# A change to a kernel

A Trainium2 kernel in Tile. Each change is traced through the code before it is run; then its result is given, and at the end why.

## The inputs

The reference program's inputs, by name, type and shape:

~~~text
x: float32 [64, 128, 128]
ctx_768: float32 [64, 77, 96]
L0_xattn_w_q: float32 [128, 1024]
L0_xattn_w_kv: float32 [96, 2048]
L0_xattn_w_out: float32 [1024, 128]
L0_xattn_b_out: float32 [128]
L0_ffn_router_w: float32 [8, 128]
L0_ffn_w1: float32 [8, 176, 128]
L0_ffn_w2: float32 [8, 128, 176]
L0_ffn_w3: float32 [8, 176, 128]
L0_ffn_sw1: float32 [176, 128]
L0_ffn_sw2: float32 [128, 176]
L0_ffn_sw3: float32 [176, 128]
~~~

## The kernel

This version passes the check below.

~~~python
from contextlib import ExitStack
import concourse.bass as bass
import concourse.tile as tile
from concourse import mybir
from concourse._compat import with_exitstack
from concourse.masks import make_identity
F32 = mybir.dt.float32
BF16 = mybir.dt.bfloat16
I32 = mybir.dt.int32
AF = mybir.ActivationFunctionType
ALU = mybir.AluOpType
AX = mybir.AxisListType
B, NQ, D = 64, 128, 128
NKV, DC = 77, 96
KP = 96
NH, HD = 16, 64
INNER = NH * HD
NT = NH * KP // 128
E, I = 8, 176
IR = I - 128
HI = 64 + IR
W1, W3, WR, W2F, W2R, WALL = 0, 128, 256, 256 + HI, 384 + HI, 512 + HI
G = 4
NG = B // G
SETS = (7, 5, 3)
QUAD = 4
def n_quads(n):
    return -(-(2 * n * G * NQ // 128 + E - 1) // QUAD)
T = G * NQ
TK = G * NKV
EPS = 1e-5
AHEAD = 2
NAT = 3
NHR = 3
NX1 = 3
DW = D + 2
NOWHERE = 1e6
LEAST = 2.0**-126
SCALE = HD ** -0.5
@with_exitstack
def xattn_moe_kernel(
    ctx: ExitStack,
    tc: tile.TileContext,
    x: bass.AP,
    ctxT: bass.AP,
    wqT: bass.AP,
    wkT: bass.AP,
    wvT: bass.AP,
    w_out: bass.AP,
    b_out: bass.AP,
    rwT: bass.AP,
    wx: bass.AP,
    wsh: bass.AP,
    out: bass.AP,
):
    nc = tc.nc
    PSUM = bass.MemoryType.PSUM
    const = ctx.enter_context(tc.tile_pool(name="const", bufs=1))
    grp = ctx.enter_context(tc.tile_pool(name="grp", bufs=2))
    dram = ctx.enter_context(tc.tile_pool(name="dram", bufs=1, space=bass.MemoryType.DRAM))
    small = ctx.enter_context(tc.tile_pool(name="small", bufs=3))
    ps_s = ctx.enter_context(tc.tile_pool(name="ps_s", bufs=1, space=PSUM))
    ps_g = ctx.enter_context(tc.tile_pool(name="ps_g", bufs=6, space=PSUM))
    fold = tc.alloc_tile_pool(name="fold", bufs=1)
    wqT_sb = fold.tile([HD, NH, D], F32, name="wqT_sb")
    wkT_sb = fold.tile([HD, NH, DC], F32, name="wkT_sb")
    wvT_sb = fold.tile([HD, NH, DC], F32, name="wvT_sb")
    wo_sb = fold.tile([HD, NH, D], F32, name="wo_sb")
    nc.sync.dma_start(out=wkT_sb, in_=wkT.rearrange("(h p) d -> p h d", p=HD))
    nc.scalar.dma_start(out=wqT_sb, in_=wqT.rearrange("(h p) d -> p h d", p=HD))
    def load_inputs(g):
        xg = grp.tile([128, G, D], F32, tag="xg", name=f"xg_{g}", bufs=2)
        nc.sync.dma_start(out=xg, in_=x[g * G : (g + 1) * G].rearrange("b t d -> t b d"))
        cT = grp.tile([DC, G, KP], F32, tag="cT", name=f"cT_{g}", bufs=3)
        nc.sync.dma_start(out=cT, in_=ctxT[:, g * G : (g + 1) * G, :])
        return xg, cT
    inputs = {0: load_inputs(0)}
    nc.scalar.dma_start(out=wvT_sb, in_=wvT.rearrange("(h p) d -> p h d", p=HD))
    nc.sync.dma_start(out=wo_sb, in_=w_out.rearrange("(h p) d -> p h d", p=HD))
    bo_sb = const.tile([128, D], F32, name="bo_sb")
    rw_sb = const.tile([D, E], F32, name="rw_sb")
    wsh_sb = const.tile([128, WALL], F32, name="wsh_sb")
    nc.scalar.dma_start(out=bo_sb, in_=b_out.rearrange("(o d) -> o d", o=1).broadcast_to([128, D]))
    nc.sync.dma_start(out=rw_sb, in_=rwT)
    nc.sync.dma_start(out=wsh_sb, in_=wsh)
    ident = const.tile([128, 128], F32, name="ident")
    make_identity(nc, ident)
    mhalf = const.tile([128, G], F32, name="mhalf")
    nc.gpsimd.memset(mhalf, -0.5)
    ats = []
    for i in range(NAT):
        a = const.tile([128, 8, KP], F32, name=f"at_{i}")
        nc.gpsimd.memset(a, 0.0)
        ats.append(a)
    most = max(SETS)
    rows = most * T + 128
    nb = QUAD * n_quads(most)
    rank = const.tile([128, G, E], F32, name="rank")
    upto = const.tile([128, E, E], F32, name="upto")
    first_row = const.tile([128, E], F32, name="first_row")
    block_no = const.tile([128, nb], F32, name="block_no")
    block_row = const.tile([128, nb], F32, name="block_row")
    ones = const.tile([128, 128], BF16, name="ones")
    before = const.tile([128, 128], BF16, name="before")
    dest = const.tile([128, most, 2 * G], F32, name="dest")
    spare = const.tile([128, nb], F32, name="spare")
    hrs = [const.tile([128, T], F32, name=f"hr_{i}") for i in range(NHR)]
    nobody = const.tile([128, DW], F32, name="nobody")
    def iota(to, pattern, base, step):
        nc.gpsimd.iota(to, pattern, base=base, channel_multiplier=step, allow_small_or_imprecise_dtypes=True)
    def more_constants():
        for e in range(E):
            nc.gpsimd.memset(rank[:, :, e : e + 1], float(E - e))
        nc.gpsimd.memset(upto, 0.0)
        for e in range(E):
            nc.gpsimd.memset(upto[:, e, : e + 1], 1.0)
            nc.gpsimd.memset(first_row[:, e : e + 1], float(e * rows))
        iota(block_no, [[1, nb]], 0, 0)
        iota(block_row, [[128, nb]], 0, 0)
        nc.gpsimd.memset(ones, 1.0)
        nc.gpsimd.affine_select(before, ones, [[1, 128]], ALU.is_gt, 0.0, base=0, channel_multiplier=-1)
        iota(dest, [[2 * T, most], [1, 2 * G]], 0, 2 * G)
        iota(spare, [[128, nb]], most * 2 * T, 1)
        for h in hrs:
            nc.gpsimd.memset(h, 0.0)
        nc.gpsimd.memset(nobody, 0.0)
        nc.gpsimd.memset(nobody[:, D : D + 1], NOWHERE)
        for to in sent:
            nc.sync.dma_start(out=to[E * rows :, :], in_=nobody)
    sent = [dram.tile([E * rows + 128, DW], F32, name=f"sent_{i}") for i in range(len(SETS))]
    answers = [dram.tile([most * 2 * T + nb * 128, D], F32, name=f"answers_{i}") for i in range(len(SETS))]
    parked = [dram.tile([128, G, D], F32, name=f"parked_{g}") for g in range(NG)]
    wkq_sb = const.tile([DC, NH, D], F32, name="wkq_sb")
    wvo_sb = const.tile([DC, NH, D], F32, name="wvo_sb")
    def bank(name, p=128):
        return ps_g.tile([128, 512], F32, tag="g", name=name)[:p]
    def fold_weights(dst, left, right, name):
        for q in range(NH // 4):
            pw = bank(f"{name}_{q}", DC)
            for k in range(4):
                h = 4 * q + k
                nc.tensor.matmul(pw[:, k * D : (k + 1) * D], left[:, h, :], right[:, h, :], start=True, stop=True)
            to = dst[:, 4 * q : 4 * q + 4, :].rearrange("p h d -> p (h d)")
            if q % 2 == 0:
                nc.scalar.copy(to, pw)
            else:
                nc.vector.tensor_copy(to, pw)
    fold_weights(wkq_sb, wkT_sb, wqT_sb, "pwq")
    fold_weights(wvo_sb, wvT_sb, wo_sb, "pwv")
    fold.release()
    bat = ctx.enter_context(tc.tile_pool(name="bat", bufs=2))
    ffn = ctx.enter_context(tc.tile_pool(name="ffn", bufs=2))
    per_set = ctx.enter_context(tc.tile_pool(name="per_set", bufs=2))
    class Norm:
        def __init__(self, name, src):
            self.name, self.src = name, src
        def stats(self):
            st = small.tile([128, G, 6], F32, tag="st", name=f"st_{self.name}")
            self.mv = small.tile([128, G, 2], F32, tag="mv", name=f"mv_{self.name}")
            for b in range(G):
                nc.vector.bn_stats(st[:, b, :], self.src[:, b, :])
            for b in range(G):
                nc.vector.bn_aggr(self.mv[:, b, :], st[:, b, :])
            ve = small.tile([128, G], F32, tag="ve", name=f"ve_{self.name}")
            nc.vector.tensor_scalar(ve, self.mv[:, :, 1], EPS, None, ALU.add)
            self.rs = small.tile([128, G], F32, tag="rs", name=f"rs_{self.name}")
            nc.gpsimd.tensor_tensor(self.rs, ve, mhalf, ALU.pow)
        def scale(self, to):
            self.to = to
            shift = small.tile([128, G], F32, tag="shift", name=f"shift_{self.name}")
            nc.vector.scalar_tensor_tensor(shift, self.mv[:, :, 0], -1.0, self.rs, ALU.mult, ALU.mult)
            for b in range(G):
                nc.scalar.activation(
                    to[:, b, :],
                    self.src[:, b, :],
                    AF.Identity,
                    scale=self.rs[:, b : b + 1],
                    bias=shift[:, b : b + 1],
                )
        def transposed(self, tag):
            pt = bank(f"pxT_{self.name}")
            for b in range(G):
                nc.tensor.transpose(pt[:, b * 128 : (b + 1) * 128], self.to[:, b, :], ident)
            xT = grp.tile([D, T], F32, tag=tag, name=f"{tag}_{self.name}")
            nc.scalar.copy(xT, pt)
            return xT
    def over_keys(a):
        return a.rearrange("p r (j o) -> p r j o", o=1).broadcast_to([128, 2, 4, NKV])
    class Attention:
        def __init__(self, g):
            self.g = g
            self.xg, self.cT = inputs.pop(g)
            self.norm = Norm(f"a{g}", self.xg)
            self.kx = grp.tile([D, NH, TK], F32, tag="kx", name=f"kx_{g}")
            self.vo, self.aT, self.at = {}, {}, {}
        def normed(self):
            xn = grp.tile([128, G, D], F32, tag="xn", name=f"xn_{self.g}", bufs=1)
            self.norm.scale(xn)
        def transpose(self):
            self.xnT = self.norm.transposed("xnT")
        def residual(self):
            self.x1 = grp.tile([128, G, D], F32, tag="x1", name=f"x1_{self.g}", bufs=NX1)
            nc.gpsimd.tensor_tensor(
                self.x1, self.xg, bo_sb.rearrange("p (o d) -> p o d", o=1).broadcast_to([128, G, D]), ALU.add
            )
        def keys(self, h):
            pk = bank(f"pk_{self.g}_{h}")
            nc.tensor.matmul(
                pk[:, :TK].rearrange("p (b k) -> p b k", k=NKV),
                wkq_sb[:, h, :],
                self.cT[:, :, :NKV],
                start=True,
                stop=True,
            )
            nc.scalar.copy(self.kx[:, h, :], pk[:, :TK])
        def scores(self, b, t):
            n = f"{self.g}_{b}_{t}"
            ts, ks = slice(b * NQ, (b + 1) * NQ), slice(b * NKV, (b + 1) * NKV)
            ps = ps_s.tile([128, 2, 512], F32, tag="s", name=f"ps_{n}")
            for r in range(2):
                h = 8 * t + 4 * r
                nc.tensor.matmul(
                    ps[:, r, : 4 * NKV].rearrange("p (j k) -> p j k", k=NKV),
                    self.xnT[:, ts],
                    self.kx[:, h : h + 4, ks],
                    start=True,
                    stop=True,
                )
            sc = ps[:, :, : 4 * NKV].rearrange("p r (j k) -> p r j k", k=NKV)
            mx = small.tile([128, 2, 4], F32, tag="mx", name=f"mx_{n}")
            nc.vector.tensor_reduce(mx, sc, AX.X, ALU.max)
            full = ats[(2 * (self.g * G + b) + t) % NAT]
            at = full.rearrange("p (r j) k -> p r j k", r=2)[:, :, :, :NKV]
            nc.vector.tensor_tensor(at, sc, over_keys(mx), ALU.subtract)
            self.at[b, t] = full
        def exps(self, b, t):
            at = self.at[b, t].rearrange("p (r j) k -> p r j k", r=2)[:, :, :, :NKV]
            nc.scalar.activation(at, at, AF.Exp, scale=SCALE)
        def weights(self, b, t):
            n = f"{self.g}_{b}_{t}"
            at = self.at[b, t].rearrange("p (r j) k -> p r j k", r=2)[:, :, :, :NKV]
            sm = small.tile([128, 2, 4], F32, tag="sm", name=f"sm_{n}")
            nc.vector.tensor_reduce(sm, at, AX.X, ALU.add)
            ri = small.tile([128, 2, 4], F32, tag="ri", name=f"ri_{n}")
            nc.vector.reciprocal(ri, sm)
            nc.gpsimd.tensor_tensor(at, at, over_keys(ri), ALU.mult)
        def values(self, b):
            self.vo[b] = vo = bat.tile([128, NT, D], F32, tag="vo", name=f"vo_{self.g}_{b}")
            for i in range(3):
                pv = bank(f"pv_{self.g}_{b}_{i}")
                for r in range(4):
                    h, k = divmod(4 * i + r, 3)
                    nc.tensor.matmul(
                        pv[r * 32 : (r + 1) * 32],
                        self.cT[:, b, 32 * k : 32 * (k + 1)],
                        wvo_sb[:, h::4, :],
                        start=True,
                        stop=True,
                    )
                dst = vo[:, i::3, :]
                src = pv.rearrange("p (m d) -> p m d", d=D)
                nc.scalar.copy(dst, src)
        def transposes(self, b, t):
            n = f"{self.g}_{b}_{t}"
            if t == 0:
                self.aT[b] = bat.tile([128, NT, NQ], F32, tag="aT", name=f"aT_{self.g}_{b}")
            aT = self.aT[b]
            keys = self.at.pop((b, t)).rearrange("p h k -> p (h k)")
            for i, m in enumerate((4, 2)):
                pa = bank(f"pa_{n}_{i}")
                for j in range(m):
                    c = 512 * i + 128 * j
                    nc.tensor.transpose(pa[:, j * NQ : (j + 1) * NQ], keys[:, c : c + 128], ident)
                dst = aT[:, 6 * t + 4 * i : 6 * t + 4 * i + m, :].rearrange("p m q -> p (m q)")
                nc.scalar.copy(dst, pa[:, : m * NQ])
        def out(self, b):
            vo, aT = self.vo.pop(b), self.aT.pop(b)
            py = bank(f"py_{self.g}_{b}")
            for m in range(NT):
                nc.tensor.matmul(py[:, :D], aT[:, m, :], vo[:, m, :], start=(m == 0), stop=(m == NT - 1))
            nc.vector.tensor_tensor(self.x1[:, b, :], py[:, :D], self.x1[:, b, :], ALU.add)
    def wide(a, shape):
        return a.rearrange("p (b o) -> p b o", o=1).broadcast_to(shape)
    def tops(a, shape):
        return a.rearrange("p (o e) -> p o e", o=1).broadcast_to(shape)
    class Set:
        def __init__(self, i, start):
            self.i, self.start, self.n = i, start, SETS[i]
            self.quads = n_quads(self.n)
            self.count = None
            self.scatters = []
            self.answered = []
    hr_no = [0]
    def gated(name, up):
        p1 = bank(f"p1_{name}")
        up(p1, W1, 128)
        p3 = bank(f"p3_{name}")
        up(p3, W3, 128)
        a = ffn.tile([128, T], F32, tag="a", name=f"a_{name}")
        nc.scalar.activation(a, p1, AF.Tanh, scale=0.5)
        u = ffn.tile([128, T], F32, tag="u", name=f"u_{name}")
        nc.vector.scalar_tensor_tensor(u, a, 1.0, p1, ALU.add, ALU.mult)
        h = ffn.tile([128, T], F32, tag="h", name=f"h_{name}", bufs=3)
        nc.vector.tensor_tensor(h, u, p3, ALU.mult)
        return h
    def gated_rest(name, up):
        pr = bank(f"ph_{name}")
        up(pr, WR, HI)
        a = ffn.tile([128, T], F32, tag="a", name=f"ar_{name}")
        nc.scalar.activation(a[:IR], pr[:IR], AF.Tanh, scale=0.5)
        u = ffn.tile([128, T], F32, tag="u", name=f"ur_{name}")
        nc.vector.scalar_tensor_tensor(u[64:HI], a[:IR], 1.0, pr[:IR], ALU.add, ALU.mult)
        hr = hrs[hr_no[0] % NHR]
        hr_no[0] += 1
        nc.vector.tensor_tensor(hr[:IR], u[64:HI], pr[64:HI], ALU.mult)
        return hr
    class Router:
        def __init__(self, g, st, x1):
            self.g, self.st, self.x1 = g, st, x1
            self.j = g - st.start if st else None
            self.norm = Norm(f"f{g}", x1)
        def t3(self, tag):
            return small.tile([128, G, E], F32, tag=tag, name=f"{tag}_{self.g}", bufs=1)
        def t2(self, tag):
            return small.tile([128, G], F32, tag=tag, name=f"{tag}_{self.g}", bufs=1)
        def stats(self):
            self.norm.stats()
        def normed(self):
            self.pay = grp.tile([128, 2, G, DW], F32, tag="pay", name=f"pay_{self.g}", bufs=1)
            self.norm.scale(self.pay[:, 0, :, :D])
        def transpose(self):
            self.x2T = self.norm.transposed("x2T")
            nc.scalar.copy(self.pay[:, 1, :, :D], self.pay[:, 0, :, :D])
        def logits(self):
            pl = bank(f"pl_{self.g}")
            for b in range(G):
                nc.tensor.matmul(
                    pl[:, b * E : (b + 1) * E], self.x2T[:, b * NQ : (b + 1) * NQ], rw_sb, start=True, stop=True
                )
            self.lg = lg = self.t3("lg")
            nc.vector.tensor_copy(lg.rearrange("p b e -> p (b e)"), pl[:, : G * E])
            m = self.t2("gm")
            nc.vector.tensor_reduce(m, lg, AX.X, ALU.max)
            self.sc = sc = self.t3("gsc")
            nc.vector.tensor_tensor(sc, lg, wide(m, sc.shape), ALU.subtract)
            nc.scalar.activation(sc, sc, AF.Exp)
        def first_max(self, src, k):
            mk = self.t2(f"gm{k}")
            nc.vector.tensor_reduce(mk, src, AX.X, ALU.max)
            eq = self.t3(f"geq{k}")
            nc.vector.tensor_tensor(eq, src, wide(mk, src.shape), ALU.is_equal)
            nc.vector.tensor_tensor(eq, eq, rank, ALU.mult)
            ik = self.t2(f"gi{k}")
            nc.vector.tensor_reduce(ik, eq, AX.X, ALU.max)
            nc.vector.tensor_tensor(self.oh[:, k], eq, wide(ik, src.shape), ALU.is_equal)
        def choose(self):
            sc = self.sc
            s = self.t2("gs")
            nc.vector.tensor_reduce(s, sc, AX.X, ALU.add)
            ri = self.t2("gri")
            nc.vector.reciprocal(ri, s)
            nc.vector.tensor_tensor(sc, sc, wide(ri, sc.shape), ALU.mult)
            nc.vector.scalar_tensor_tensor(sc, sc, LEAST, sc, ALU.is_ge, ALU.mult)
            self.oh = small.tile([128, 2, G, E], F32, tag="oh", name=f"oh_{self.g}", bufs=1)
            self.first_max(sc, 0)
        def choose_second(self):
            rest = self.t3("grest")
            nc.vector.scalar_tensor_tensor(rest, self.oh[:, 0], -2.0, self.sc, ALU.mult, ALU.add)
            self.first_max(rest, 1)
        def place(self):
            st, g, j, oh = self.st, self.g, self.j, self.oh
            sel = small.tile([128, G, E], BF16, tag="sel", name=f"sel_{g}", bufs=2)
            nc.vector.tensor_tensor(sel, oh[:, 0], oh[:, 1], ALU.add)
            pr = bank(f"pr_{g}")[:, : G * E]
            nc.tensor.matmul(pr, before, sel.rearrange("p b e -> p (b e)"), start=True, stop=False)
            if j:
                nc.tensor.matmul(
                    pr.rearrange("p (b e) -> p b e", e=E), ones, tops(st.count, [128, G, E]), start=False, stop=False
                )
            for k in range(1, G):
                nc.tensor.matmul(
                    pr[:, k * E :],
                    ones,
                    sel[:, : G - k, :].rearrange("p b e -> p (b e)"),
                    start=False,
                    stop=(k == G - 1),
                )
            at = self.t3("place")
            nc.vector.tensor_tensor(
                at, pr.rearrange("p (b e) -> p b e", e=E), tops(first_row, [128, G, E]), ALU.add
            )
            pos = small.tile([128, 2 * G], F32, tag="pos", name=f"pos_{g}", bufs=1)
            for src, to, by in ((at, pos, 1.0), (self.lg, self.pay[:, :, :, D + 1].rearrange("p c b -> p c b"), 0.5)):
                m = small.tile([128, 2, G, E], F32, tag="picked", name=f"picked_{g}", bufs=2)
                for k in range(2):
                    nc.vector.scalar_tensor_tensor(m[:, k], oh[:, k], by, src, ALU.mult, ALU.mult)
                if to is pos:
                    nc.vector.tensor_reduce(pos, m.rearrange("p c b e -> p (c b) e"), AX.X, ALU.add)
                else:
                    nc.vector.tensor_reduce(to, m, AX.X, ALU.add)
            self.row = small.tile([128, 2 * G], I32, tag="row", name=f"row_{g}", bufs=2)
            nc.vector.tensor_copy(self.row, pos)
            nc.vector.tensor_copy(
                self.pay[:, :, :, D], dest[:, j, :].rearrange("p (c b) -> p c b", c=2)
            )
            count = small.tile([128, E], BF16, tag="count", name=f"count_{g}", bufs=2)
            part = small.tile([128, E], F32, tag="part", name=f"part_{g}", bufs=1)
            nc.vector.tensor_reduce(part, sel.rearrange("p b e -> p e b"), AX.X, ALU.add)
            if j:
                nc.vector.tensor_tensor(count, part, st.count, ALU.add)
            else:
                nc.vector.tensor_copy(count, part)
            st.count = count
        def send(self, c, b):
            st = self.st
            i = c * G + b
            ins = nc.gpsimd.indirect_dma_start(
                out=sent[st.i],
                out_offset=bass.IndirectOffsetOnAxis(ap=self.row[:, i : i + 1], axis=0),
                in_=self.pay[:, c, b, :],
                in_offset=None,
            )
            for other in st.scatters:
                tc.declare_no_dep(ins.ins, other.ins, reason="rows of their own")
            st.scatters.append(ins)
        def up(self, to, c, m):
            nc.tensor.matmul(to[:m], wsh_sb[:, c : c + m], self.x2T, start=True, stop=True)
        def shared_up(self):
            self.h = gated(f"s{self.g}", self.up)
        def shared_rest(self):
            self.hr = gated_rest(f"s{self.g}", self.up)
        def shared_down(self):
            py = bank(f"pf_{self.g}")
            for b in range(G):
                ts = slice(b * NQ, (b + 1) * NQ)
                nc.tensor.matmul(py[:, ts], self.h[:, ts], wsh_sb[:, W2F:W2R], start=True, stop=False)
                nc.tensor.matmul(py[:, ts], self.hr[:, ts], wsh_sb[:, W2R:], start=False, stop=True)
            x1f = self.x1.rearrange("p b d -> p (b d)")
            nc.vector.scalar_tensor_tensor(x1f, py, 0.5, x1f, ALU.mult, ALU.add)
        def park(self):
            nc.sync.dma_start(out=parked[self.g], in_=self.x1)
    class Dense(Router):
        def __init__(self, g, st, x1):
            super().__init__(g, st, x1)
            self.w, self.he, self.hre = {}, {}, {}
        def gates(self):
            sel = self.t3("place")
            nc.vector.tensor_tensor(sel, self.oh[:, 0], self.oh[:, 1], ALU.add)
            self.gate = self.t3("gate")
            nc.vector.scalar_tensor_tensor(self.gate, self.lg, 0.5, sel, ALU.mult, ALU.mult)
        def load(self, e):
            self.w[e] = ffn.tile([128, WALL], F32, tag="w", name=f"w_d{e}", bufs=3 * QUAD)
            nc.sync.dma_start(out=self.w[e], in_=wx[e * 128 : (e + 1) * 128, :])
        def up_of(self, e):
            def up(to, c, m):
                nc.tensor.matmul(to[:m], self.w[e][:, c : c + m], self.x2T, start=True, stop=True)
            return up
        def first(self, e):
            self.he[e] = gated(f"d{e}", self.up_of(e))
        def rest(self, e):
            self.hre[e] = gated_rest(f"d{e}", self.up_of(e))
        def down(self, e):
            py = bank(f"pd_{e}")
            for b in range(G):
                ts = slice(b * NQ, (b + 1) * NQ)
                nc.tensor.matmul(py[:, ts], self.he[e][:, ts], self.w[e][:, W2F:W2R], start=True, stop=False)
                nc.tensor.matmul(py[:, ts], self.hre[e][:, ts], self.w[e][:, W2R:], start=False, stop=True)
            for b in range(G):
                nc.vector.scalar_tensor_tensor(
                    self.x1[:, b, :],
                    py[:, b * NQ : (b + 1) * NQ],
                    self.gate[:, b, e : e + 1],
                    self.x1[:, b, :],
                    ALU.mult,
                    ALU.add,
                )
                if e == E - 1:
                    nc.sync.dma_start(out=out[self.g * G + b], in_=self.x1[:, b, :])
    def values(a, most):
        return nc.values_load_multi_w_load_instructions(
            a,
            engines=[mybir.EngineType.SP],
            min_val=0,
            max_val=most,
            skip_runtime_bounds_check_because="counts and tables lie in this range whatever the inputs",
        )[1]
    def tables(st):
        n = st.i
        nq = QUAD * st.quads
        pc = bank(f"pc_{n}")[:, :E]
        nc.tensor.matmul(pc, ones, st.count, start=True, stop=True)
        def t(tag, *shape):
            return small.tile([128, *shape], F32, tag=tag, name=f"{tag}_{n}", bufs=1)
        cnt = t("cnt", E)
        nc.vector.tensor_copy(cnt, pc)
        end = small.tile([128, E], I32, tag="end", name=f"end_{n}", bufs=1)
        nc.vector.tensor_tensor(end, cnt, first_row, ALU.add)
        ends = values(end[0:1, : E // 2], E * rows - 128) + values(end[0:1, E // 2 :], E * rows - 128)
        for r0 in ends:
            ins = nc.sync.dma_start(out=sent[n][bass.ds(r0, 128), :], in_=nobody)
            for other in st.scatters:
                tc.declare_no_dep(ins.ins, other.ins, reason="rows of their own")
            st.scatters.append(ins)
        nj = st.n * G
        c1 = t("c1", E, nj)
        nc.vector.tensor_tensor(c1, wide(cnt, c1.shape), tops(block_row[:, :nj], c1.shape), ALU.is_gt)
        blocks = t("blocks", E)
        nc.vector.tensor_reduce(blocks, c1, AX.X, ALU.add)
        c2 = t("c2", E, E)
        nc.vector.tensor_tensor(c2, upto, tops(blocks, c2.shape), ALU.mult)
        last = t("last", E)
        nc.vector.tensor_reduce(last, c2, AX.X, ALU.add)
        c3 = t("c3", nq, E)
        nc.vector.tensor_tensor(c3, wide(block_no[:, :nq], c3.shape), tops(last, c3.shape), ALU.is_ge)
        ex = t("ex", nq)
        nc.vector.tensor_reduce(ex, c3, AX.X, ALU.add)
        nc.vector.tensor_tensor(c3, c3, tops(blocks, c3.shape), ALU.mult)
        done = t("done", nq)
        nc.vector.tensor_reduce(done, c3, AX.X, ALU.add)
        r = t("r", nq)
        nc.vector.scalar_tensor_tensor(r, done, -128.0, block_row[:, :nq], ALU.mult, ALU.add)
        nc.vector.scalar_tensor_tensor(r, ex, float(rows), r, ALU.mult, ALU.add)
        st.from_row = per_set.tile([128, nq], I32, tag="from_row", name=f"from_row_{n}")
        nc.vector.tensor_scalar(st.from_row, r, float(E * rows), None, ALU.min)
        st.w_row = per_set.tile([128, nq], I32, tag="w_row", name=f"w_row_{n}")
        nc.vector.tensor_scalar(st.w_row, ex, float(E - 1), 128.0, ALU.min, ALU.mult)
    class Quad:
        def __init__(self, st, q):
            self.st, self.q, self.name = st, q, f"{st.i}_{q}"
        def load(self):
            st = self.st
            self.w = []
            self.xb = ffn.tile([128, QUAD, DW], F32, tag="xb", name=f"xb_{self.name}", bufs=4)
            first = slice(QUAD * self.q, QUAD * (self.q + 1))
            froms = values(st.from_row[0:1, first], E * rows)
            wrows = values(st.w_row[0:1, first], (E - 1) * 128)
            for j in range(QUAD):
                w = ffn.tile([128, WALL], F32, tag="w", name=f"w_{self.name}_{j}", bufs=3 * QUAD)
                ins = nc.sync.dma_start(out=self.xb[:, j, :], in_=sent[st.i][bass.ds(froms[j], 128), :])
                for other in st.scatters:
                    tc.add_manual_dep(
                        ins.ins,
                        other.ins.name,
                        mybir.DependencyInfo(mybir.DependencyClass.Sync, mybir.DependencyReason.DATA),
                        reason="rows of this block",
                    )
                nc.sync.dma_start(out=w, in_=wx[bass.ds(wrows[j], 128), :])
                self.w.append(w)
        def transpose(self):
            pt = bank(f"pt_{self.name}")
            for j in range(QUAD):
                nc.tensor.transpose(pt[:, j * 128 : (j + 1) * 128], self.xb[:, j, :D], ident)
            self.xT = ffn.tile([D, T], F32, tag="xT", name=f"xT_{self.name}")
            nc.scalar.copy(self.xT, pt)
            self.to = small.tile([128, QUAD], I32, tag="to", name=f"to_{self.name}")
            nc.vector.tensor_tensor(
                self.to, self.xb[:, :, D], spare[:, QUAD * self.q : QUAD * (self.q + 1)], ALU.min
            )
        def up(self, to, c, m):
            for j in range(QUAD):
                ts = slice(j * 128, (j + 1) * 128)
                nc.tensor.matmul(to[:m, ts], self.w[j][:, c : c + m], self.xT[:, ts], start=True, stop=True)
        def first(self):
            self.h = gated(self.name, self.up)
        def rest(self):
            self.hr = gated_rest(self.name, self.up)
        def down(self):
            py = bank(f"pq_{self.name}")
            for j in range(QUAD):
                ts = slice(j * 128, (j + 1) * 128)
                nc.tensor.matmul(py[:, ts], self.h[:, ts], self.w[j][:, W2F:W2R], start=True, stop=False)
                nc.tensor.matmul(py[:, ts], self.hr[:, ts], self.w[j][:, W2R:], start=False, stop=True)
            self.y = ffn.tile([128, QUAD, D], F32, tag="y", name=f"y_{self.name}")
            for j in range(QUAD):
                nc.scalar.mul(self.y[:, j, :], py[:, j * 128 : (j + 1) * 128], self.xb[:, j, D + 1 : D + 2])
        def answer(self, j):
            st = self.st
            ins = nc.gpsimd.indirect_dma_start(
                out=answers[st.i],
                out_offset=bass.IndirectOffsetOnAxis(ap=self.to[:, j : j + 1], axis=0),
                in_=self.y[:, j, :],
                in_offset=None,
            )
            for other in st.answered:
                tc.declare_no_dep(ins.ins, other.ins, reason="rows of their own")
            st.answered.append(ins)
    class Combine:
        def __init__(self, st, j):
            self.st, self.j = st, j
        def load(self):
            st, j = self.st, self.j
            self.ya = ffn.tile([128, 3, G, D], F32, tag="ya", name=f"ya_{st.i}_{j}")
            nc.sync.dma_start(out=self.ya[:, 0], in_=parked[st.start + j])
            nc.sync.dma_start(
                out=self.ya[:, 1:].rearrange("p c b d -> p (c b) d"),
                in_=answers[st.i][j * 2 * T : (j + 1) * 2 * T, :].rearrange("(p k) d -> p k d", p=128),
            )
        def add(self):
            for c in range(1, 3):
                nc.vector.tensor_tensor(self.ya[:, 0], self.ya[:, 0], self.ya[:, c], ALU.add)
        def store(self):
            g = self.st.start + self.j
            nc.sync.dma_start(out=out[g * G : (g + 1) * G].rearrange("b t d -> t b d"), in_=self.ya[:, 0])
    units = [(g, b, t) for g in range(NG) for b in range(G) for t in range(2)]
    plan = {}
    def at(when, *steps):
        plan.setdefault(when, []).extend(steps)
    atts = {}
    routers = {}
    sets = []
    def attention_of(g):
        if g not in atts:
            atts[g] = Attention(g)
        return atts[g]
    def prepare(g, k):
        a = attention_of(g)
        if k < 8:
            a.keys(2 * k)
            a.keys(2 * k + 1)
        elif k == 8:
            a.norm.stats()
            a.residual()
        elif k == 9:
            a.normed()
        elif k == 10:
            a.transpose()
    def load_group(g):
        inputs[g] = load_inputs(g)
    for g in range(NG):
        p = 16 * g
        if g + 1 < NG:
            if g + 2 < NG:
                at(p + 3, lambda g=g: load_group(g + 2))
            for k, when in enumerate((0, 1, 2, 3, 4, 5, 7, 8)):
                at(p + when, lambda g=g, k=k: prepare(g + 1, k))
            at(p + 8, lambda g=g: prepare(g + 1, 8))
            at(p + 9, lambda g=g: prepare(g + 1, 9))
            at(p + 10, lambda g=g: prepare(g + 1, 10))
    def route(g, step, *args):
        if g not in routers:
            st = next((s for s in sets if s.start <= g < s.start + s.n), None)
            routers[g] = (Router if st else Dense)(g, st, atts[g].x1)
        getattr(routers[g], step)(*args)
    def routing(g, p, *steps):
        for k, step in steps:
            at(p + k, lambda step=step: route(g, step))
    g = 0
    for i, n in enumerate(SETS):
        sets.append(Set(i, g))
        g += n
    assert g == NG - 1
    for g in range(NG):
        p = 16 * (g + 1)
        routing(g, p, (0, "stats"), (1, "normed"), (2, "transpose"), (3, "logits"), (4, "choose"), (5, "choose_second"))
    for st in sets:
        for g in range(st.start, st.start + st.n):
            p = 16 * (g + 1)
            routing(g, p, (7, "place"), (11, "shared_up"), (12, "shared_rest"), (14, "shared_down"), (17, "park"))
            for k in range(4):
                for c in range(2):
                    at(p + 8 + k, lambda g=g, c=c, b=k: routers[g].send(c, b))
        at(p + 9, lambda st=st: tables(st))
        st.ready = p + 15
    end = 16 * NG
    routing(NG - 1, end, (3, "shared_up"), (4, "shared_rest"), (6, "gates"), (6, "shared_down"))
    for e in range(E):
        p = end + 5 + 2 * e
        at(p - 3, lambda e=e: route(NG - 1, "load", e))
        at(p, lambda e=e: route(NG - 1, "first", e))
        at(p + 1, lambda e=e: route(NG - 1, "rest", e))
        at(p + 2, lambda e=e: route(NG - 1, "down", e))
    for st, after in zip(sets, sets[1:] + [None]):
        until = after.ready - 4 if after else end + 10
        for q in range(st.quads):
            quad = Quad(st, q)
            p = st.ready + (until - st.ready) * q // (st.quads - 1)
            at(p - 3, quad.load)
            at(p, quad.transpose)
            at(p + 1, quad.first)
            at(p + 2, quad.rest)
            at(p + (4 if after else 3), quad.down)
            for j in range(QUAD):
                at(p + 5 + j // 2, lambda quad=quad, j=j: quad.answer(j))
        for j in range(st.n):
            c = Combine(st, j)
            at(p + 8 + 2 * j, c.load)
            at(p + 11 + 2 * j, c.add)
            at(p + 12 + 2 * j, c.store)
    def run(when):
        for step in plan.pop(when, ()):
            step()
    def unit(k):
        g, b, t = units[k]
        return attention_of(g), b, t
    for k in (0, 1, 2, 3, 8, 4, 5, 9, 6, 7, 10):
        prepare(0, k)
    if NG > 1:
        load_group(1)
    for k in range(AHEAD):
        a, b, t = unit(k)
        a.scores(b, t)
        a.exps(b, t)
        a.weights(b, t)
        if k == 0:
            more_constants()
    for k in range(len(units) + 1):
        ahead = unit(k + AHEAD) if k + AHEAD < len(units) else None
        if ahead:
            ahead[0].scores(*ahead[1:])
        if k and k % 2 == 0:
            a, b, t = unit(k - 1)
            a.out(b)
        if k == len(units):
            break
        run(2 * k)
        a, b, t = unit(k)
        a.transposes(b, t)
        if ahead:
            ahead[0].exps(*ahead[1:])
        if t == 1:
            a.values(b)
        run(2 * k + 1)
        if ahead:
            ahead[0].weights(*ahead[1:])
    while plan:
        run(min(plan))
    last = {}
    for ins in list(nc.cur_bb.bb.instructions):
        before_it = last.get(ins.engine)
        if before_it is not None:
            tc.add_manual_dep(
                ins,
                before_it.name,
                mybir.DependencyInfo(mybir.DependencyClass.NoSync, mybir.DependencyReason.DATA),
                reason="program order",
            )
        last[ins.engine] = ins
def _laid_out(inputs):
    import numpy as np
    a = {k: np.asarray(v) for k, v in inputs.items()}
    f = np.float32
    def packed(w1, w3, w2):
        w = np.zeros((128, WALL), f)
        w[:, W1:W3] = w1[:128].T
        w[:, W3:WR] = w3[:128].T
        w[:, WR : WR + IR] = w1[128:].T
        w[:, WR + 64 : W2F] = w3[128:].T
        w[:, W2F:W2R] = w2[:, :128].T
        w[:IR, W2R:] = w2[:, 128:].T
        return w
    w1, w2, w3 = (a[f"L0_ffn_w{n}"] for n in (1, 2, 3))
    return {
        "x": a["x"],
        "ctxT": np.pad(a["ctx_768"].transpose(2, 0, 1), ((0, 0), (0, 0), (0, KP - NKV))),
        "wqT": a["L0_xattn_w_q"].T,
        "wkT": a["L0_xattn_w_kv"][:, :INNER].T,
        "wvT": a["L0_xattn_w_kv"][:, INNER:].T,
        "w_out": a["L0_xattn_w_out"],
        "b_out": a["L0_xattn_b_out"],
        "rwT": a["L0_ffn_router_w"].T,
        "wx": np.concatenate([packed(w1[e], w3[e], w2[e]) for e in range(E)]),
        "wsh": packed(a["L0_ffn_sw1"], a["L0_ffn_sw3"], a["L0_ffn_sw2"]),
    }
def kernel(**inputs):
    import numpy as _np
    import concourse.bacc as _bacc
    import concourse.tile as _tile
    from concourse.bass_utils import run_bass_kernel_spmd as _run
    nc = _bacc.Bacc("TRN2", target_bir_lowering=False, num_devices=1)
    arrays, args = {}, []
    for name, v in _laid_out(inputs).items():
        v = _np.ascontiguousarray(v)
        arrays[f"in_{name}_dram"] = v
        args.append(nc.dram_tensor(f"in_{name}_dram", v.shape, mybir.dt.from_np(v.dtype), kind="ExternalInput").ap())
    out = nc.dram_tensor("out_0_dram", (B, NQ, D), F32, kind="ExternalOutput").ap()
    with _tile.TileContext(nc) as tc:
        xattn_moe_kernel(tc, *args, out)
    r = _run(nc, [arrays], core_ids=[0])
    return r.results[0]["out_0_dram"]
~~~

## The check

Each version is built for the chip and then run in the instruction-level simulator with its race detector on. The run must end, and the outputs must be finite and agree with the reference within bounds. A version can fail by a data race, a semaphore race, a deadlock, NaN or inf, wrong values, a read of memory that it has not written, or a refusal by the build. The simulator fills memory that was never written with NaN and refuses most reads of bytes that still belong to an earlier tile. Tile gives a tile its slot at its first write; tiles of one tag take their slots in the order in which the code first writes them, while other ready work may be reordered; a deadlock over slots is found when the kernel is built.

## Change 1, to the kernel above

~~~diff
--- before.py
+++ after.py
@@ -42,6 +42,7 @@
     ctx: ExitStack,
     tc: tile.TileContext,
     x: bass.AP,
+    xT: bass.AP,
     ctxT: bass.AP,
     wqT: bass.AP,
     wkT: bass.AP,
@@ -69,11 +70,14 @@
     nc.sync.dma_start(out=wkT_sb, in_=wkT.rearrange("(h p) d -> p h d", p=HD))
     nc.scalar.dma_start(out=wqT_sb, in_=wqT.rearrange("(h p) d -> p h d", p=HD))
     def load_inputs(g):
+        bs = slice(g * G, (g + 1) * G)
+        cT = grp.tile([DC, G, KP], F32, tag="cT", name=f"cT_{g}", bufs=3)
+        nc.sync.dma_start(out=cT, in_=ctxT[:, bs, :])
+        xgT = grp.tile([D, T], F32, tag="xgT", name=f"xgT_{g}", bufs=2)
+        nc.sync.dma_start(out=xgT.rearrange("d (b t) -> d b t", t=NQ), in_=xT[:, bs, :])
         xg = grp.tile([128, G, D], F32, tag="xg", name=f"xg_{g}", bufs=2)
-        nc.sync.dma_start(out=xg, in_=x[g * G : (g + 1) * G].rearrange("b t d -> t b d"))
-        cT = grp.tile([DC, G, KP], F32, tag="cT", name=f"cT_{g}", bufs=3)
-        nc.sync.dma_start(out=cT, in_=ctxT[:, g * G : (g + 1) * G, :])
-        return xg, cT
+        nc.sync.dma_start(out=xg, in_=x[bs].rearrange("b t d -> t b d"))
+        return xg, xgT, cT
     inputs = {0: load_inputs(0)}
     nc.scalar.dma_start(out=wvT_sb, in_=wvT.rearrange("(h p) d -> p h d", p=HD))
     nc.sync.dma_start(out=wo_sb, in_=w_out.rearrange("(h p) d -> p h d", p=HD))
@@ -134,19 +138,28 @@
     wvo_sb = const.tile([DC, NH, D], F32, name="wvo_sb")
     def bank(name, p=128):
         return ps_g.tile([128, 512], F32, tag="g", name=name)[:p]
-    def fold_weights(dst, left, right, name):
-        for q in range(NH // 4):
-            pw = bank(f"{name}_{q}", DC)
-            for k in range(4):
-                h = 4 * q + k
-                nc.tensor.matmul(pw[:, k * D : (k + 1) * D], left[:, h, :], right[:, h, :], start=True, stop=True)
-            to = dst[:, 4 * q : 4 * q + 4, :].rearrange("p h d -> p (h d)")
-            if q % 2 == 0:
-                nc.scalar.copy(to, pw)
-            else:
-                nc.vector.tensor_copy(to, pw)
-    fold_weights(wkq_sb, wkT_sb, wqT_sb, "pwq")
-    fold_weights(wvo_sb, wvT_sb, wo_sb, "pwv")
+    def folded(q, left, right, name):
+        pw = bank(f"{name}_{q}", DC)
+        for k in range(4):
+            h = 4 * q + k
+            nc.tensor.matmul(pw[:, k * D : (k + 1) * D], left[:, h, :], right[:, h, :], start=True, stop=True)
+        return pw
+    for q in range(NH // 4):
+        pw = folded(q, wkT_sb, wqT_sb, "pwq").rearrange("p (h d) -> p h d", d=D)
+        mean = small.tile([DC, 4], F32, tag="wmean", name=f"wmean_{q}", bufs=2)
+        nc.vector.tensor_reduce(mean, pw, AX.X, ALU.add)
+        nc.vector.tensor_scalar(mean, mean, SCALE / D, None, ALU.mult)
+        nc.vector.scalar_tensor_tensor(
+            wkq_sb[:, 4 * q : 4 * q + 4, :],
+            pw,
+            SCALE,
+            mean.rearrange("p (h o) -> p h o", o=1).broadcast_to([DC, 4, D]),
+            ALU.mult,
+            ALU.subtract,
+        )
+    for q in range(NH // 4):
+        to = wvo_sb[:, 4 * q : 4 * q + 4, :].rearrange("p h d -> p (h d)")
+        nc.scalar.copy(to, folded(q, wvT_sb, wo_sb, "pwv"))
     fold.release()
     bat = ctx.enter_context(tc.tile_pool(name="bat", bufs=2))
     ffn = ctx.enter_context(tc.tile_pool(name="ffn", bufs=2))
@@ -189,15 +202,10 @@
     class Attention:
         def __init__(self, g):
             self.g = g
-            self.xg, self.cT = inputs.pop(g)
+            self.xg, self.xgT, self.cT = inputs.pop(g)
             self.norm = Norm(f"a{g}", self.xg)
             self.kx = grp.tile([D, NH, TK], F32, tag="kx", name=f"kx_{g}")
             self.vo, self.aT, self.at = {}, {}, {}
-        def normed(self):
-            xn = grp.tile([128, G, D], F32, tag="xn", name=f"xn_{self.g}", bufs=1)
-            self.norm.scale(xn)
-        def transpose(self):
-            self.xnT = self.norm.transposed("xnT")
         def residual(self):
             self.x1 = grp.tile([128, G, D], F32, tag="x1", name=f"x1_{self.g}", bufs=NX1)
             nc.gpsimd.tensor_tensor(
@@ -221,7 +229,7 @@
                 h = 8 * t + 4 * r
                 nc.tensor.matmul(
                     ps[:, r, : 4 * NKV].rearrange("p (j k) -> p j k", k=NKV),
-                    self.xnT[:, ts],
+                    self.xgT[:, ts],
                     self.kx[:, h : h + 4, ks],
                     start=True,
                     stop=True,
@@ -235,7 +243,7 @@
             self.at[b, t] = full
         def exps(self, b, t):
             at = self.at[b, t].rearrange("p (r j) k -> p r j k", r=2)[:, :, :, :NKV]
-            nc.scalar.activation(at, at, AF.Exp, scale=SCALE)
+            nc.scalar.activation(at, at, AF.Exp, scale=self.norm.rs[:, b : b + 1])
         def weights(self, b, t):
             n = f"{self.g}_{b}_{t}"
             at = self.at[b, t].rearrange("p (r j) k -> p r j k", r=2)[:, :, :, :NKV]
@@ -552,10 +560,6 @@
                 nc.tensor.transpose(pt[:, j * 128 : (j + 1) * 128], self.xb[:, j, :D], ident)
             self.xT = ffn.tile([D, T], F32, tag="xT", name=f"xT_{self.name}")
             nc.scalar.copy(self.xT, pt)
-            self.to = small.tile([128, QUAD], I32, tag="to", name=f"to_{self.name}")
-            nc.vector.tensor_tensor(
-                self.to, self.xb[:, :, D], spare[:, QUAD * self.q : QUAD * (self.q + 1)], ALU.min
-            )
         def up(self, to, c, m):
             for j in range(QUAD):
                 ts = slice(j * 128, (j + 1) * 128)
@@ -570,6 +574,10 @@
                 ts = slice(j * 128, (j + 1) * 128)
                 nc.tensor.matmul(py[:, ts], self.h[:, ts], self.w[j][:, W2F:W2R], start=True, stop=False)
                 nc.tensor.matmul(py[:, ts], self.hr[:, ts], self.w[j][:, W2R:], start=False, stop=True)
+            self.to = small.tile([128, QUAD], I32, tag="to", name=f"to_{self.name}")
+            nc.vector.tensor_tensor(
+                self.to, self.xb[:, :, D], spare[:, QUAD * self.q : QUAD * (self.q + 1)], ALU.min
+            )
             self.y = ffn.tile([128, QUAD, D], F32, tag="y", name=f"y_{self.name}")
             for j in range(QUAD):
                 nc.scalar.mul(self.y[:, j, :], py[:, j * 128 : (j + 1) * 128], self.xb[:, j, D + 1 : D + 2])
@@ -619,11 +627,8 @@
             a.keys(2 * k + 1)
         elif k == 8:
             a.norm.stats()
+        elif k == 9:
             a.residual()
-        elif k == 9:
-            a.normed()
-        elif k == 10:
-            a.transpose()
     def load_group(g):
         inputs[g] = load_inputs(g)
     for g in range(NG):
@@ -631,11 +636,8 @@
         if g + 1 < NG:
             if g + 2 < NG:
                 at(p + 3, lambda g=g: load_group(g + 2))
-            for k, when in enumerate((0, 1, 2, 3, 4, 5, 7, 8)):
+            for k, when in enumerate((0, 1, 2, 3, 4, 5, 7, 8, 2, 12)):
                 at(p + when, lambda g=g, k=k: prepare(g + 1, k))
-            at(p + 8, lambda g=g: prepare(g + 1, 8))
-            at(p + 9, lambda g=g: prepare(g + 1, 9))
-            at(p + 10, lambda g=g: prepare(g + 1, 10))
     def route(g, step, *args):
         if g not in routers:
             st = next((s for s in sets if s.start <= g < s.start + s.n), None)
@@ -692,7 +694,7 @@
     def unit(k):
         g, b, t = units[k]
         return attention_of(g), b, t
-    for k in (0, 1, 2, 3, 8, 4, 5, 9, 6, 7, 10):
+    for k in (0, 1, 8, 2, 3, 4, 5, 9, 6, 7):
         prepare(0, k)
     if NG > 1:
         load_group(1)
@@ -751,6 +753,7 @@
     w1, w2, w3 = (a[f"L0_ffn_w{n}"] for n in (1, 2, 3))
     return {
         "x": a["x"],
+        "xT": a["x"].transpose(2, 0, 1),
         "ctxT": np.pad(a["ctx_768"].transpose(2, 0, 1), ((0, 0), (0, 0), (0, KP - NKV))),
         "wqT": a["L0_xattn_w_q"].T,
         "wkT": a["L0_xattn_w_kv"][:, :INNER].T,
~~~

### Trace

1. Hunks in order.
- Signature: new DRAM operand `xT`.
- `load_inputs`: new tile `xgT`, pool `grp`, tag "xgT", `bufs=2`, [128, 512] F32. SP order is now cT, xgT, xg.
- Fold: `folded` returns a PSUM bank. `wkq_sb` gets the scaled value minus a mean (new tag "wmean", `bufs=2`), and `wvo_sb` is copied by ScalarE.
- `Attention`: `xn` and `xnT` go. `scores` reads `xgT`, and `exps` takes `scale=self.norm.rs[:, b : b + 1]`.
- `Quad`: the write of `to` moves from `transpose` to `down`.
- `prepare` and plan: stats at p+2, residual at p+12, k == 10 dropped.
- `_laid_out`: new entry "xT".

2. Operand order. The dict gives x, xT, ctxT and the signature reads x, xT, ctxT. `a["x"].transpose(2, 0, 1)` is [128, 64, 128]. `xT[:, bs, :]` is [128, 4, 128], matching the "d b t" view of `xgT`. `xT` in the closure is the parameter, because the local inside `transposed` has its own scope. Names and shapes agree.

3. Does the algebra hold? pw[c, h, d] is summed over d, times SCALE/D, and subtracted from SCALE·pw. Each row therefore sums to zero over d, and x·kx equals (x − mean)·kx. The remaining factor `rs` is positive and per query. Queries are the partitions of `at`, so taking the maximum first and multiplying inside Exp is sound: `nc.scalar.activation(at, at, AF.Exp, scale=self.norm.rs[:, b : b + 1])`. Values agree up to rounding.

4. Are the fold operands legal? `scalar_tensor_tensor` has one PSUM tensor, `pw`, and one SBUF tensor, `mean`. The Trainium skill's PSUM page allows a VectorE instruction at most one tensor input from PSUM, so this fits. `pw` spans 96 partitions and 512 columns, one bank. The output is [96, 4, 128] in SBUF, and all operands start at partition 0.

5. Does `rs` live long enough? It now must last through `exps`. Tag "rs" has 3 slots, written in the order a0, a1 (run 2), f0 (16), a2 (18), f1 (32), a3 (34). a2 takes a0's slot. a0's last reader is the exps of unit 7, in loop k=5 after run(10), before 18. f1 takes f0's slot at 32, after `normed` at 17, and a3 takes a1's slot at 34, after unit 15's exps at k=13 (after run 26). In general a_{g+1} is read until about 16g+26 and overwritten at 16g+34. No conflict.

6. Residual at p+12. x1_{g+1} is first added to by `out` in group g+1, at 16(g+1)+4, so 16g+12 is in time. Its slot, of three, was x1_{g-2}'s, whose park is at 16(g-1)+17 = 16g+1. `xg_g` is read by stats at 16(g-1)+2 and residual at 16(g-1)+12 = 16g−4, both before load_group(g+2) at 16g+3. The `xg` load finds its slot already past its readers in program order.

7. Does `xgT` have the same room? `xgT_{g+2}` is written at run 16g+3 into the slot of `xgT_g`. The readers of `xgT_g` are the scores matmuls of units 8g to 8g+7. Unit m's scores are issued at the head of iteration k = m − 2, so the last is at k = 8g+5, just before run(16g+10). The load is thus placed on SP before the last readers of its slot have been issued on TensorE.
- First trip, g=0: the load of `xgT_2` at run 3 waits for scores of unit 7 at k=5, before run(10).
- Formerly `xnT` was written at p+10 by ScalarE from a PE transpose, and SP was not involved.

The question becomes whether TensorE, before those last scores, needs anything that SP issues after the load.

8. Early groups. For g = 0 to 6 nothing TensorE runs in runs 16g+3 to 16g+9 comes from a later SP DMA. Parks go to DRAM, and keys of group g+1 use a cT loaded one group earlier. For g=7 the load is at 115 and the last scores stand before 122. `tables` at 121 puts `values` and the `nobody` writes on SP, but its own matmul needs only `st.count`. The first quad load is at 124. These waits end.

9. Middle trip, g=8: load_group(10) at run 131. Set 0 has n=7, so its quads number ceil((56+7)/4) = 16. Its last group is 6, so p = 112 and ready = 127. Set 1's last group is 11, p = 192, ready = 207, so until = 203. Quad starts are 127 + 76q//15: 127, 132, 137, 142 and so on. Quad 2 has load at 134 and transpose at 137.
- SP: `xgT_10` (run 131), then `xb` of quad 2 (run 134).
- TensorE: quad 2's `nc.tensor.transpose(... self.xb[:, j, :D], ident)` (run 137, end of k=68), then scores of unit 71 (head of k=69), the last reader of `xgT_8`.

10. Can either queue step around this? The closing loop ties each instruction to the previous one on its engine: `tc.add_manual_dep(ins, before_it.name, ... reason="program order")`, so neither SP nor TensorE may reorder. The cycle is: the `xgT_10` load needs the `xgT_8` slot, which needs scores of unit 71. Those stand behind quad 2's transpose, which needs quad 2's `xb`. That DMA stands on SP behind the `xgT_10` load. Every link is fixed.

11. Could the slot differ? Tag "xgT" has `bufs=2` and one allocation per group: 8, 9, 10. At run 131 groups 8 and 9 hold both slots. Group 9 has not started its scores, so its slot is no earlier way out. `cT_10` just before has three buffers and passes: its slot is cT_7's, last read by unit 63's values at k=63, before run(127).

12. Remaining places.
- `to` is written in `down` at p+4 (p+3 in the last set) and read by `answer` at p+5 and p+6. The writer comes first, and `xb` is still read by the `nc.scalar.mul` in the same step.
- Prologue: stats of group 0 follow two key steps, and `rs` is ready before the first exps.
- SBUF in `grp` loses 2 KiB of `xn` and trades `xnT` for an equal `xgT`, so space shrinks.

13. Weighing. Values, operands, `rs` lifetime and space close. The two-slot `xgT` prefetch at p+3 forms a cycle through SP and TensorE at group 8 with quad 2, on every schedule, since both orders are pinned. Because slots are assigned while the kernel is built, the cycle should show there, before any simulation. Forecast: a deadlock over the `xgT` slot.

Verdict before the run: it deadlocks (chance of passing: 4 in 100).

### Result

The version deadlocked.

~~~text
DeadlockException: Deadlock detected!
Tile xgT_10_4692 (needed by I-4693, InstDMACopy from kernel.py::77) is waiting for a slot of tag 'xgT' of pool 'grp' (bufs=2); all of that tag's slots are held by xgT_8_3489, xgT_9_4016.
If the tiles on a line above must be live at the same time, raise bufs= for their tag or give some of them another tag.
  line 779, in kernel: with _tile.TileContext(nc) as tc:
~~~

## Trying a fix

Steps 9 and 10 found this fault: the message's xgT_10, waiting while xgT_8 and xgT_9 hold both slots, is their load_group(10) at run 131, caught in the cycle through quad 2. A repair must put each load behind its slot's last scores; `p + 10` does, without more SBUF.

~~~diff
--- before.py
+++ after.py
@@ -636,5 +636,5 @@
         if g + 1 < NG:
             if g + 2 < NG:
-                at(p + 3, lambda g=g: load_group(g + 2))
+                at(p + 10, lambda g=g: load_group(g + 2))
             for k, when in enumerate((0, 1, 2, 3, 4, 5, 7, 8, 2, 12)):
                 at(p + when, lambda g=g, k=k: prepare(g + 1, k))
~~~

The last scores on xgT_g are emitted before run(16g+10), so the load of xgT_{g+2} now waits only for earlier instructions, and no cycle remains. The slots of xg and cT are also past their readers. Group g+2 is first used by keys at 16g+16, after the load. Tile sizes and counts stay as they are. The remaining risk is a value or race fault that the deadlock hid; the folded mean and the life of rs count against one. Chance of passing: 92 in 100.

The patched version passed the check.

The pass confirms that the cycle is gone and that no other fault of the check lay behind it; the patched version was not run on a chip. The patch cures the fault. The try's sentence that a repair must put each load behind its slot's last scores is too strict: a load may stand ahead of them where neither they nor anything in front of them on TensorE needs work behind that load on SP, as step 8 finds for the early groups. The patch gives up prefetch distance: `xg` and `cT`, which did not need it, are also issued seven runs later on SP. Moving the `xgT` load alone, or a third `xgT` buffer, would be other places to mend.

## Why change 1 failed

The deciding rule: a load that needs a slot must not precede, on its in-order queue, work that feeds that slot's last reader or the instructions in front of it on the reader's own in-order queue. It follows from the closing "program order" loop, the two slots and the code's order of emission. The kernel before the change was protected because ScalarE wrote `xnT` at p+10, only one group ahead, with SP not involved.

On a chip. The build stops while the instructions are being ordered, so no program exists and nothing reaches a chip.

The trace in hindsight. Steps 9 and 10 decided it, and they hold: the runs of both loads, quad 2's transpose, the place of the last scores and the two pinned queues. Recounting gives the same 16 quads and the same starts. Step 11's holders match the message, and the result settles the doubt about the slot.

The patched version keeps the changed algebra, the lifetime of `rs` and the moved write of `to`, so its pass supports steps 3, 5 and 12. No step rested on left-out lines.

To carry over. When a change turns an on-chip result into a tile prefetched by DMA in an in-order queue, compare the load's place with the last reader of the slot it takes, and check whether that reader needs, or stands behind work that needs, later loads of the same queue.
